# A change to a kernel

A Trainium2 kernel in raw Bass. Each change is traced through the code before it is run; then its result is given, and at the end why.

## The inputs

The reference program's inputs, by name, type and shape:

~~~text
L0_attn_a_x: float32 [2, 1024, 512]
L0_attn_a_w_in: float32 [2560, 512]
L0_attn_a_w_out: float32 [512, 512]
L0_attn_b_Wq1: float32 [512, 512]
L0_attn_b_Wq2: float32 [512, 512]
L0_attn_b_Wk: float32 [512, 512]
L0_attn_b_Wv: float32 [512, 512]
L0_attn_b_Wlam: float32 [512, 16]
L0_attn_b_Wo: float32 [512, 512]
L0_ffn_w_gate_up: float32 [4096, 512]
L0_ffn_w_proj: float32 [512, 2048]
~~~

## The kernel

This version passes the check below. Parts that the changes do not touch are left out, as marked.

~~~python
from contextlib import ExitStack
import concourse.bass as bass
from concourse import mybir
F32 = mybir.dt.float32
F32R = mybir.dt.float32r
BF16 = mybir.dt.bfloat16
F16 = mybir.dt.float16
ALU = mybir.AluOpType
ACT = mybir.ActivationFunctionType
AX = mybir.AxisListType
ds = bass.ds
P = 128
D = 512
NB, S = 2, 1024
NT = NB * S
BLK = 512
NBLK = NT // BLK
TPB = BLK // P
KT = D // P
HEADS, HD = 16, 32
CH = 64
NCH = BLK // CH
HID = 4 * D
MT = HID // P
GROUP = 64
FLOOR = 1e-6
LN_EPS = 1e-5
RMS_EPS = 1.1920928955078125e-07
UP = 1024.0
class Steps:
    def __init__(self, eng, sem, per=0, before=0, turn=0):
        self.eng, self.sem, self.per, self.before, self.turn, self.k = eng, sem, per, before, turn, 0
    def did(self, ins):
        ins.then_inc(self.sem, 1)
        self.k += 1
        return ins
    def value(self):
        return self.before + self.turn * self.per + self.k
    def settle(self):
        self.eng.wait_ge(self.sem, self.value())
class Norm:
    def __init__(self, nc, ctx, tag, core, rows=None):
        sem = lambda n: ctx.enter_context(nc.semaphore(f"{tag}_{n}"))
        sb = lambda n, w, dt=F32: ctx.enter_context(nc.sbuf_tensor(f"{tag}_{n}", [P, w], dt))
        self.core = core
        self.stats_seen = sem("stats_seen")
        self.var_ready, self.root_ready = sem("var_ready"), sem("root_ready")
        self.rows_ready, self.turned, self.high_stored, self.stored = (
            sem("rows_ready"), sem("turned"), sem("high_stored"), sem("stored"))
        self.stats, self.mv = sb("stats", TPB * 6), sb("mv", TPB * 2)
        self.var, self.root, self.inv = sb("var", TPB), sb("root", TPB), sb("inv", TPB)
        self.rows = rows or [sb(f"rows{i}", D) for i in range(2)]
# ... lines 53 to 80 left out
    def half(self, blk, which, t):
        h = self.core["hT16"]
        return h[:, ds(blk * (2 * KT * BLK) + which * KT * BLK, KT * BLK)].rearrange(
            "p (k t) -> p k t", k=KT)[:, :, t * P:(t + 1) * P]
    def bank(self, t):
        return self.core["norm_banks"][t % 2][:, :].rearrange("p (k t) -> p k t", k=KT)
    def act(self, eng, blk, turn, split):
        eng.wait_ge(self.var_ready, turn + 1)
        eng.activation(self.root[:, :], self.var[:, :], ACT.Sqrt).then_inc(self.root_ready, 1)
        for t in range(TPB):
            eng.wait_ge(self.turned, turn * TPB + t + 1)
            if split:
                eng.activation(self.half(blk, 0, t), self.bank(t), ACT.Copy).then_inc(self.high_stored, 1)
            else:
                h = self.core["hT"][:, ds(blk * (KT * BLK), KT * BLK)].rearrange(
                    "p (k t) -> p k t", k=KT)[:, :, t * P:(t + 1) * P]
                eng.activation(h, self.bank(t), ACT.Copy).then_inc(self.stored, 1)
    def pe(self, eng, turn):
        for t in range(TPB):
            eng.wait_ge(self.rows_ready, turn * TPB + t + 1)
            if t >= 2:
                eng.wait_ge(self.stored, turn * TPB + t - 1)
            for k in range(KT):
                last = eng.transpose(self.bank(t)[:, k, :], self.rows[t % 2][:, k * P:(k + 1) * P],
                                     self.core["ident"][:, :])
            last.then_inc(self.turned, 1)
NAMES = ("q", "k", "v", "a", "g")
COL = {n: i * D for i, n in enumerate(NAMES)}
NSTEP = NBLK * KT
NP = 3
PIECES = NSTEP * NP
DEPTH = 3
HPQ = TPB * (P // HD)
NORMS = [("in", 0, -9), ("in", 1, 0), ("in", 2, 1), ("mid", 0, 4), ("in", 3, 5), ("mid", 1, 8), ("mid", 2, 12),
         ("mid", 3, NSTEP)]
NORM_NTH = {(kind, blk): g for g, (kind, blk, _) in enumerate(NORMS)}
STATS_IN = {at: g for g, (_, _, at) in enumerate(NORMS)}
ROOT_IN = {at + 1: g for g, (_, _, at) in enumerate(NORMS)}
TURN_IN = {at + 2: g for g, (_, _, at) in enumerate(NORMS)}
OUT_IN = {KT * (i + 1): i for i in range(NBLK - 1)}
TURN_USES = []
# ... lines 122 to 127 left out
def lows_by(g, t):
    return sum(TPB for n, (kind, _, _) in enumerate(NORMS) if kind == "mid" and n < g) + t + 1
class FeedForward:
    def __init__(self, nc, ctx, tag, core, mem, out=None):
        sem = lambda n: ctx.enter_context(nc.semaphore(f"{tag}_{n}"))
        self.core, self.out, self.W, self.hT = core, out, core["W"], core["hT16"]
        self.h, self.hi, self.lo, self.sg, self.sq, self.acc, self.rinv = mem
        self.made_up, self.gated, self.hidden, self.squared, self.sq_added = (
            sem("made_up"), sem("gated"), sem("hidden"), sem("squared"), sem("sq_added"))
        self.summed, self.rooted, self.scaled, self.high, self.low = (
            sem("summed"), sem("rooted"), sem("scaled"), sem("high"), sem("low"))
        self.down, self.added, self.vec = sem("down"), sem("added"), sem("s_vec")
        self.halves_read = sem("halves_read")
        self.bank = core["banks"]
    def down_bank(self, j, t):
        return self.bank[t if j == NBLK - 1 else TPB + t]
# ... lines 144 to 160 left out
    def sum_squares(self, pe, i):
        pe.wait_ge(self.sq_added, i * MT + MT)
        pe.wait_ge(self.hidden, i * MT + MT)
        pe.matmul(self.bank[2], self.core["ones"][:, :], self.acc, start=True, stop=True).then_inc(self.summed, 1)
    def finish(self, pe, j, following=None, between=lambda m: None):
        for m in range(MT):
            pe.wait_ge(self.high, j * MT + m + 1)
            pe.wait_ge(self.low, j * MT + m + 1)
            if m == 0:
                if j == NBLK - 1:
                    pe.wait_ge(self.rooted, NBLK)
                    pe.wait_ge(self.hidden, NBLK * MT)
                elif j:
                    pe.wait_ge(self.added, j * TPB)
            for t in range(TPB):
                for half, src in enumerate((self.hi, self.lo)):
                    last = pe.matmul(self.down_bank(j, t), src[:, m * BLK + t * P:m * BLK + (t + 1) * P],
                                     self.W[:, KT * 2 * HID + m * D:KT * 2 * HID + (m + 1) * D],
                                     start=(m + half == 0), stop=(m == MT - 1 and half == 1))
                if m == MT - 1:
                    last.then_inc(self.down, 1)
            if m < MT - 1:
                last.then_inc(self.halves_read, 1)
            if m == 1 and following is not None:
                self.sum_squares(pe, following)
            between(m)
    def gate(self, act, i, m):
        n = i * MT + m
        act.wait_ge(self.made_up, n + 1)
        if n >= 2:
            act.wait_ge(self.hidden, n - 1)
        act.activation(self.sg[m % 2], self.bank[m % 2 * 2], ACT.Silu, scale=1.0 / UP).then_inc(self.gated, 1)
    def square(self, act, i, m):
        n = i * MT + m
        act.wait_ge(self.hidden, n + 1)
        if n >= 2:
            act.wait_ge(self.sq_added, n - 1)
        act.activation(self.sq[m % 2], self.h[:, m * BLK:(m + 1) * BLK], ACT.Square).then_inc(self.squared, 1)
    def root(self, act, i):
        act.wait_ge(self.summed, i + 1)
        if i:
            act.wait_ge(self.scaled, i * MT)
        act.activation(self.rinv, self.bank[2], ACT.Sqrt, bias=self.core["eps_up"][:, 0:1],
                       scale=1.0 / (HID * UP * UP)).then_inc(self.rooted, 1)
    def high_half(self, act, i, m):
        act.wait_ge(self.scaled, i * MT + m + 1)
        if i and m < MT - 1:
            act.wait_ge(self.halves_read, (i - 1) * (MT - 1) + m + 1)
        elif i:
            act.wait_ge(self.down, i * TPB)
        act.activation(self.hi[:, m * BLK:(m + 1) * BLK], self.h[:, m * BLK:(m + 1) * BLK],
                       ACT.Copy).then_inc(self.high, 1)
    def gates(self, act, i, between=lambda m: None):
        for m in range(MT):
            self.gate(act, i, m)
            if m:
                self.square(act, i, m - 1)
            between(m)
        self.square(act, i, MT - 1)
    def add_square(self, dve, i, m):
        n = i * MT + m
        dve.wait_ge(self.squared, n + 1)
        if m == 0:
            if i:
                dve.wait_ge(self.summed, i)
            dve.tensor_copy(self.acc, self.sq[0]).then_inc(self.sq_added, 1)
        else:
            dve.wait_ge(self.sq_added, n)
            dve.tensor_tensor(self.acc, self.acc, self.sq[m % 2], ALU.add).then_inc(self.sq_added, 1)
    def hidden_unit(self, dve, i, m):
        dve.wait_ge(self.gated, i * MT + m + 1)
        dve.scalar_tensor_tensor(self.h[:, m * BLK:(m + 1) * BLK], self.bank[m % 2 * 2 + 1], 1.0 / UP,
                                 self.sg[m % 2], ALU.mult, ALU.mult).then_inc(self.hidden, 1)
    def hidden_units(self, dve, i, between=lambda m: None):
        for m in range(MT):
            self.hidden_unit(dve, i, m)
            if m:
                self.add_square(dve, i, m - 1)
            between(m)
        self.add_square(dve, i, MT - 1)
    def invert(self, dve, i):
        dve.wait_ge(self.rooted, i + 1)
        dve.reciprocal(self.rinv, self.rinv).then_inc(self.vec, 1)
        dve.wait_ge(self.vec, i + 1)
    def scale(self, dve, i, m):
        hm = self.h[:, m * BLK:(m + 1) * BLK]
        dve.tensor_tensor(hm, hm, self.rinv, ALU.mult).then_inc(self.scaled, 1)
    def low_half(self, dve, i, m):
        a, b = m * BLK, (m + 1) * BLK
        dve.wait_ge(self.high, i * MT + m + 1)
        dve.tensor_tensor(self.lo[:, a:b], self.h[:, a:b], self.hi[:, a:b], ALU.subtract).then_inc(self.low, 1)
    def halves(self, dve, i):
        self.invert(dve, i)
        for m in range(MT + 1):
            if m < MT:
                self.scale(dve, i, m)
            if m:
                self.low_half(dve, i, m - 1)
    def first_halves_and_second_block(self, dve):
        self.invert(dve, 0)
        for m in range(MT + 1):
            if m < MT:
                self.scale(dve, 0, m)
            if m:
                self.low_half(dve, 0, m - 1)
                dve.wait_ge(self.low, m)
                self.hidden_unit(dve, 1, m - 1)
            if m > 1:
                self.add_square(dve, 1, m - 2)
        self.add_square(dve, 1, MT - 1)
    def add(self, dve, j, t):
        xt = self.core["x"][:, (j * TPB + t) * D:(j * TPB + t + 1) * D]
        dve.scalar_tensor_tensor(xt, self.down_bank(j, t), 1.0 / UP, xt, ALU.mult, ALU.add).then_inc(self.added, 1)
    def adds(self, dve, j):
        for t in range(TPB):
            dve.wait_ge(self.down, j * TPB + t + 1)
            self.add(dve, j, t)
def phase_second(nc, core, out):
    with ExitStack() as ctx:
        sb = lambda n, w, dt=F32: ctx.enter_context(nc.sbuf_tensor("f2_" + n, [P, w], dt))
# ... lines 281 to 284 left out
        quarter_loaded = [ctx.enter_context(nc.semaphore(f"f2_quarter_loaded{q}")) for q in range(4)]
        down_loaded, stored = ctx.enter_context(nc.semaphore("f2_down_loaded")), ctx.enter_context(
            nc.semaphore("f2_stored"))
        W = core["W"]
# ... lines 289 to 291 left out
            def weights(m):
                if m % 4 == 0:
                    pe.wait_ge(quarter_loaded[m // 4], 32)
# ... lines 295 to 320 left out
        def _(dve):
            ff.hidden_units(dve, 0)
            ff.first_halves_and_second_block(dve)
            for i in range(1, NBLK):
                ff.halves(dve, i)
                ff.adds(dve, i - 1)
                if i + 1 < NBLK:
                    ff.hidden_units(dve, i + 1)
            ff.adds(dve, NBLK - 1)
# ... lines 330 to 332 left out
        def _(sp):
            for q in range(4):
                for part in range(2):
                    cols = slice(part * HID + q * D, part * HID + (q + 1) * D)
                    sp.dma_start(gu[:, :, cols], gu_dram[:, :, cols]).then_inc(quarter_loaded[q], 16)
            sp.dma_start(W[:, KT * 2 * HID:], core["W_dram"][:, KT * 2 * HID:]).then_inc(down_loaded, 16)
            for i in range(NBLK):
                sp.wait_ge(ff.added, i * TPB + TPB)
                sp.dma_start(out[i * BLK:(i + 1) * BLK, :].rearrange("(t p) d -> p t d", p=P),
                             core["x"][:, i * TPB * D:(i + 1) * TPB * D].rearrange("p (t d) -> p t d", t=TPB)
                             ).then_inc(stored, 16)
            sp.wait_ge(stored, 16 * NBLK)
LAST = NORM_NTH["mid", NBLK - 1]
FULL = {j: len(NORMS) + j for j in range(NBLK - 1)}
def phase_first(nc, core, x_in, w_inT, w_outT, w_guT, w_pT, wq1, wq2, wk):
    with ExitStack() as ctx:
        sem = lambda n: ctx.enter_context(nc.semaphore("a_" + n))
        sb = lambda n, w, dt=F32: ctx.enter_context(nc.sbuf_tensor("a_" + n, [P, w], dt))
# ... lines 351 to 381 left out
        tanhed, sigmoided, v_kept, g_kept, y_ready = (
            sem("tanhed"), sem("sigmoided"), sem("v_kept"), sem("g_kept"), sem("y_ready"))
        out_done, out_added = sem("out_done"), sem("out_added")
        w_abs, w_sign, group_summed = sem("w_abs"), sem("w_sign"), sem("group_summed")
        scaled, hits, made = sem("scaled"), sem("hits"), sem("made")
# ... lines 387 to 393 left out
        def ring(s, j):
            return bank[(5 * s + j) % 4]
        def row_of(g, t):
            if g == 0:
                return yT[:, t * BLK:(t + 1) * BLK]
            return (t1, t2, prefix, a_sb)[t][:, :]
        def turn_bank(g, t):
            at = 4 + t if g >= LAST else 6 + t % 2
            return bank[at].rearrange("p (k t) -> p k t", k=KT)
        def out_bank(i, t):
            return bank[4 + t if i == NBLK - 1 else 6 + t % 2]
        def of(g):
            return NORMS[g][:2] if g < len(NORMS) else ("full", g - len(NORMS))
        def half(blk, which, t):
            at = (2 * blk + which) * KT * BLK
            return h16[:, at:at + KT * BLK].rearrange("p (k t) -> p k t", k=KT)[:, :, t * P:(t + 1) * P]
        def whole(blk, t):
            return core["hT"][:, blk * KT * BLK:(blk + 1) * KT * BLK].rearrange(
                "p (k t) -> p k t", k=KT)[:, :, t * P:(t + 1) * P]
        def x_tile(blk, t):
            return x[:, (blk * TPB + t) * D:(blk * TPB + t + 1) * D]
        @block.sync
        def _(sp):
            def rows(i, t0, t1, to):
                sp.dma_start(x[:, (i * TPB + t0) * D:(i * TPB + t1) * D].rearrange("p (t d) -> p t d", t=t1 - t0),
                             x_in[i * BLK + t0 * P:i * BLK + t1 * P, :].rearrange("(t p) d -> p t d", p=P)
                             ).then_inc(to, 16)
            def column(c, n, to):
                at = COL[n] + c * P
                sp.dma_start(win[:, :].rearrange("p (k n) -> p k n", k=KT)[:, :, at:at + P],
                             w_inT.rearrange("(k p) n -> p k n", p=P)[:, :, at:at + P]).then_inc(to, 16)
# ... lines 425 to 435 left out
            first_weights(sp, core, wq1, wq2, wk)
            sp.wait_ge(made, PIECES)
            sp.dma_start(core["W_dram"], W[:, :]).then_inc(w_stored, 16)
            sp.wait_ge(w_stored, 16)
        @block.tensor
        def _(pe):
            def free(use):
                n = TURN_USES.index(use)
                before = [u for u in TURN_USES[:n] if u[2] % 2 == use[2] % 2]
                if before:
                    kind, g, t = before[-1]
                    if kind == "out":
                        pe.wait_ge(out_added, g * TPB + t + 1)
                    elif NORMS[g][0] == "in":
                        pe.wait_ge(kept, g * TPB + t + 1)
                    else:
                        pe.wait_ge(low_kept, lows_by(g, t))
            def turn(g, t):
                if g < LAST:
                    free(("norm", g, t))
                elif g == LAST:
                    pe.wait_ge(out_added, (NBLK - 1) * TPB + t + 1)
                else:
                    pe.wait_ge(ff.added, (g - len(NORMS)) * TPB + t + 1)
                pe.wait_ge(rows_ready, g * TPB + t + 1)
                for k in range(KT):
                    last = pe.transpose(turn_bank(g, t)[:, k, :], row_of(g, t)[:, k * P:(k + 1) * P],
                                        core["ident"][:, :])
                last.then_inc(turned, 1)
            def output(i, t):
                if i < NBLK - 1:
                    free(("out", i, t))
                if t == 0:
                    pe.wait_ge(wo_loaded, 16)
                    pe.wait_ge(y_ready, (i + 1) * KT)
                for k in range(KT):
                    last = pe.matmul(out_bank(i, t), yT[:, k * BLK + t * P:k * BLK + (t + 1) * P],
                                     wout[:, k * D:(k + 1) * D], start=(k == 0), stop=(k == KT - 1))
                last.then_inc(out_done, 1)
            def project(s, j):
                i, c = divmod(s, KT)
                name = NAMES[j]
                if i == 0:
                    if c == 0:
                        pe.wait_ge(w_loaded[name], 16)
                    elif j == 0:
                        pe.wait_ge(column_loaded[c], 16 * 5)
                if c == 0 and j == 0:
                    pe.wait_ge(kept, (NORM_NTH["in", i] + 1) * TPB)
                if j == 4:
                    pe.wait_ge(act_took, 3 * s + 1)
                elif s:
                    if j == 0:
                        pe.wait_ge(dve_took, 2 * s - 1)
                    elif j == 1:
                        pe.wait_ge(act_took, 3 * s - 1)
                    elif j == 2:
                        pe.wait_ge(dve_took, 2 * s)
                    else:
                        pe.wait_ge(act_took, 3 * s)
                for k in range(KT):
                    at = k * 5 * D + COL[name] + c * P
                    last = pe.matmul(ring(s, j), win[:, at:at + P],
                                     core["hT"][:, (i * KT + k) * BLK:(i * KT + k + 1) * BLK],
                                     start=(k == 0), stop=(k == KT - 1))
                last.then_inc(proj_done, 1)
            def group(n):
                pe.wait_ge(w_abs, n + 1)
                if n:
                    pe.wait_ge(scaled, n)
                pe.matmul(bank[5], core["groupones"][:, :], wabs[n % DEPTH], start=True,
                          stop=True).then_inc(group_summed, 1)
            def head_squares(s):
                pe.wait_ge(squared, s + 1)
                if s:
                    pe.wait_ge(q_scaled, s)
                for t in range(TPB):
                    heads = P // HD
                    last = pe.matmul(bank[4][:, t * heads:(t + 1) * heads], qq[:, t * P:(t + 1) * P],
                                     head_cols[:, :], start=True, stop=True)
                last.then_inc(sq_summed, 1)
            def spread(s):
                pe.wait_ge(spread_root, s + 1)
                for t in range(TPB):
                    last = pe.transpose(bank[4][:, t * P:(t + 1) * P], qq[:, t * P:(t + 1) * P], core["ident"][:, :])
                last.then_inc(spread_done, 1)
            pe.wait_ge(ident_ready, 1)
            for t in range(TPB):
                turn(0, t)
            pe.wait_ge(const_ready, 1)
            for s in range(NSTEP):
                project(s, 0)
                group(NP * s)
                project(s, 1)
                head_squares(s)
                project(s, 2)
                group(NP * s + 1)
                if s in OUT_IN:
                    for t in (0, 1):
                        output(OUT_IN[s], t)
                if s in TURN_IN:
                    for t in (0, 1):
                        turn(TURN_IN[s], t)
                project(s, 3)
                spread(s)
                if s in OUT_IN:
                    for t in (2, 3):
                        output(OUT_IN[s], t)
                if s in TURN_IN:
                    for t in (2, 3):
                        turn(TURN_IN[s], t)
                project(s, 4)
                group(NP * s + 2)
            def weights(m):
                if m < 2:
                    pe.wait_ge(dve_took, 2 * NSTEP - 1 + m)
                    pe.wait_ge(act_took, 3 * NSTEP - 1 + m)
                if m % 4 == 0:
                    pe.wait_ge(made, NP * (NSTEP - KT + 2 + m // 8) + m // 4 % 2 + 1)
            def gated_rest(m):
                if 3 <= m < 7:
                    output(NBLK - 1, m - 3)
                if 10 <= m < 14:
                    turn(LAST, m - 10)
            def turn_block(j):
                def between(m):
                    if m in (7, 9, 11, 13):
                        turn(FULL[j], (m - 7) // 2)
                return between
            pe.wait_ge(low_kept, TPB)
            ff.up(pe, 0, weights=weights, between=gated_rest)
            ff.sum_squares(pe, 0)
            pe.wait_ge(low_kept, 2 * TPB)
            ff.up(pe, 1)
            pe.wait_ge(made, PIECES)
            ff.finish(pe, 0, following=1)
            pe.wait_ge(low_kept, 3 * TPB)
            ff.up(pe, 2, between=turn_block(0))
            pe.wait_ge(kept, (FULL[0] + 1) * TPB)
            ff.finish(pe, 1, following=2)
            pe.wait_ge(low_kept, 4 * TPB)
            ff.up(pe, 3, between=turn_block(1))
            pe.wait_ge(kept, (FULL[1] + 1) * TPB)
            ff.finish(pe, 2, following=3)
            ff.finish(pe, 3, between=turn_block(2))
        @block.scalar
        def _(act):
            def load(n):
                s, j = divmod(n, NP)
                i, c = divmod(s, KT)
                if j < 2:
                    src = w_guT[i * P:(i + 1) * P, (2 * c + j) * D:(2 * c + j + 1) * D]
                else:
                    src = w_pT[(i * KT + c) * P:(i * KT + c + 1) * P, :]
                act.dma_start(stage[n % 2], src).then_inc(piece_loaded[n % 2], 16)
            def piece(n):
                act.wait_ge(piece_loaded[n % 2], 16 * (n // 2 + 1))
                if n >= DEPTH:
                    act.wait_ge(made, n - DEPTH + 1)
                act.activation(wabs[n % DEPTH], stage[n % 2], ACT.Abs).then_inc(w_abs, 1)
                act.activation(sign[n % DEPTH], stage[n % 2], ACT.Sign).then_inc(w_sign, 1)
                if n + 2 < PIECES:
                    act.wait_ge(w_sign, n + 1)
                    load(n + 2)
            def root(g):
                act.wait_ge(var_ready, g + 1)
                act.activation(dev[g % 2][:, :], var[g % 2][:, :], ACT.Sqrt).then_inc(root_ready, 1)
            def keep(g, t):
                kind, blk = of(g)
                act.wait_ge(turned, g * TPB + t + 1)
                act.activation(half(blk, 0, t) if kind == "mid" else whole(blk, t), turn_bank(g, t),
                               ACT.Copy).then_inc(kept, 1)
            load(0)
            load(1)
            root(0)
            act.preload_act_table_set("sigmoid_and_others")
            for t in range(TPB):
                keep(0, t)
            act.wait_ge(const_ready, 1)
            for s in range(NSTEP):
                piece(NP * s)
                act.wait_ge(proj_done, 5 * s + 1)
                if s:
# ... lines 619 to 624 left out
                act.activation(ring(s, 1), ring(s, 1), ACT.Tanh).then_inc(tanhed, 1)
                piece(NP * s + 1)
                act.wait_ge(proj_done, 5 * s + 3)
                if s >= 2:
# ... lines 629 to 643 left out
                act.activation(ring(s, 3), ring(s, 3), ACT.Sigmoid, bias=core["two"][:, 0:1]).then_inc(sigmoided, 1)
                piece(NP * s + 2)
                if s in TURN_IN:
                    for t in (2, 3):
# ... lines 648 to 654 left out
            def gated_rest(m):
                if m == 8:
                    root(LAST)
                if 11 <= m < 15:
                    keep(LAST, m - 11)
            def keep_block(j):
                def between(m):
                    if m == 2:
                        root(FULL[j])
                    if m in (8, 10, 12, 14):
                        keep(FULL[j], (m - 8) // 2)
                return between
            ff.gates(act, 0, between=gated_rest)
            ff.root(act, 0)
            act.wait_ge(made, PIECES)
            for m in range(MT):
                ff.gate(act, 1, m)
                if m:
                    ff.square(act, 1, m - 1)
                ff.high_half(act, 0, m)
            ff.square(act, 1, MT - 1)
            for i in range(1, NBLK):
                ff.root(act, i)
                for m in range(MT):
                    ff.high_half(act, i, m)
                if i + 1 < NBLK:
                    ff.gates(act, i + 1, between=keep_block(i - 1))
            root(FULL[2])
            for t in range(TPB):
                keep(FULL[2], t)
        @block.gpsimd
        def _(pool):
            pool.memset(core["ident"][:, :], 0.0).then_inc(zeroed, 1)
            pool.wait_ge(zeroed, 1)
            pool.affine_select(out=core["ident"][:, :], in_=core["ident"][:, :], compare_op=ALU.not_equal,
                               fill=1.0, base=0, pattern=[[-1, P]], channel_multiplier=1).then_inc(ident_ready, 1)
            pool.memset(core["ones"][:, :], 1.0).then_inc(zeroed, 1)
            p = Steps(pool, gp)
            for n in range(PIECES):
                s, j = divmod(n, NP)
                i, c = divmod(s, KT)
                b = n % DEPTH
                pool.wait_ge(hits, n + 1)
                pool.wait_ge(w_sign, n + 1)
                p.did(pool.tensor_tensor(sc[b], sc[b], wabs[b], ALU.subtract))
                p.settle()
                p.did(pool.tensor_tensor(sc[b], sc[b], wabs[b], ALU.add))
                p.settle()
                p.did(pool.tensor_tensor(hit[b], hit[b], sc[b], ALU.mult))
                p.settle()
                if j < 2:
                    at = i * HID * 2 + (2 * c + j) * D
                else:
                    at = KT * 2 * HID + (i * KT + c) * D
                pool.tensor_tensor(W[:, at:at + D], hit[b], sign[b], ALU.mult).then_inc(made, 1)
        @block.vector
        def _(dve):
            v = Steps(dve, vec)
            did, settle = v.did, v.settle
            did(dve.memset(core["groupones"][:, :], 0.0))
            did(dve.memset(head_cols[:, :], 0.0))
            settle()
            for g in range(P // GROUP):
                did(dve.memset(core["groupones"][g * GROUP:(g + 1) * GROUP, g * GROUP:(g + 1) * GROUP], 1.0))
            for g in range(P // HD):
                did(dve.memset(head_cols[g * HD:(g + 1) * HD, g:g + 1], 1.0))
            did(dve.memset(core["two"][:, :], 2.0))
            did(dve.memset(core["eps_up"][:, :], RMS_EPS / (UP * UP)))
            did(dve.memset(a_first[:, :], 0.0))
            settle()
            dve.sem_inc(const_ready, 1)
            def normal_stats(g):
                kind, blk = of(g)
                b = g % 2
                for t in range(TPB):
                    if g == 0:
                        dve.wait_ge(first_loaded[t], 16)
                    elif kind == "in" and t == 0:
                        dve.wait_ge(x_loaded[blk], 16)
                    did(dve.bn_stats(stats[b][:, 6 * t:6 * t + 6], x_tile(blk, t)))
                settle()
                for t in range(TPB):
                    did(dve.bn_aggr(mv[b][:, 2 * t:2 * t + 2], stats[b][:, 6 * t:6 * t + 6]))
                settle()
                did(dve.tensor_scalar(var[b][:, :], mv[b][:, 1:2 * TPB:2], LN_EPS,
                                      1.0 / (UP * UP) if kind == "mid" else 1.0, ALU.add, ALU.mult))
                settle()
                dve.sem_inc(var_ready, 1)
            def normal_rows(g):
                _, blk = of(g)
                b = g % 2
                dve.wait_ge(root_ready, g + 1)
                did(dve.reciprocal(inv[b][:, :], dev[b][:, :]))
                settle()
                for t in range(TPB):
                    dve.tensor_scalar(row_of(g, t), x_tile(blk, t), mv[b][:, 2 * t:2 * t + 1], inv[b][:, t:t + 1],
                                      ALU.subtract, ALU.mult).then_inc(rows_ready, 1)
            def keep_low(g, t):
                kind, blk = of(g)
                if kind == "mid":
                    dve.wait_ge(kept, g * TPB + t + 1)
                    dve.tensor_tensor(half(blk, 1, t), turn_bank(g, t), half(blk, 0, t),
                                      ALU.subtract).then_inc(low_kept, 1)
            def add_out(i, t):
                dve.wait_ge(out_done, i * TPB + t + 1)
                dve.tensor_tensor(x_tile(i, t), x_tile(i, t), out_bank(i, t), ALU.add).then_inc(out_added, 1)
            def quantise(n):
                b = n % DEPTH
                dve.wait_ge(group_summed, n + 1)
                if n >= DEPTH:
                    dve.wait_ge(made, n - DEPTH + 1)
                dve.tensor_scalar(sc[b], bank[5], 1.0 / GROUP, 1e-8, ALU.mult, ALU.max).then_inc(scaled, 1)
                dve.wait_ge(scaled, n + 1)
                dve.scalar_tensor_tensor(hit[b], sc[b], 257.0 / 512, wabs[b],
                                         ALU.mult, ALU.is_lt).then_inc(hits, 1)
            def finish(s):
                i, c = divmod(s, KT)
                vc = v_sb[s % 2]
                dve.wait_ge(q_scaled, s + 1)
                did(dve.tensor_tensor(t1[:, :], prefix[:, :], t2[:, :], ALU.mult))
                settle()
                did(dve.tensor_tensor(t1[:, :], t1[:, :], vc, ALU.subtract))
                settle()
                dve.wait_ge(g_kept, s + 1)
                did(dve.tensor_tensor(t1[:, :], t1[:, :], g_sb, ALU.mult))
                settle()
                if i and c == 0:
                    dve.wait_ge(out_done, i * TPB)
                if s < KT:
                    dve.wait_ge(turned, TPB)
                dve.tensor_tensor(yT[:, c * BLK:(c + 1) * BLK], t1[:, :], vc, ALU.add).then_inc(y_ready, 1)
                dve.wait_ge(y_ready, s + 1)
            normal_stats(0)
            normal_rows(0)
            for s in range(NSTEP):
                i, c = divmod(s, KT)
                if s:
                    finish(s - 1)
                g = TURN_IN.get(s)
                if g is not None:
                    normal_rows(g)
                quantise(NP * s)
                dve.wait_ge(sq_summed, s + 1)
                did(dve.tensor_scalar(mean[:, :], bank[4][:, 0:HPQ], 1.0 / HD, RMS_EPS, ALU.mult, ALU.add))
                settle()
                if s:
                    dve.wait_ge(spread_root, s)
                dve.reciprocal(inv_q[:, :], mean[:, :]).then_inc(inv_ready, 1)
                if g is not None:
                    dve.wait_ge(turned, g * TPB + 1)
                dve.wait_ge(tanhed, s + 1)
                dve.wait_ge(v_kept, s + 1)
                did(dve.scalar_tensor_tensor(t1[:, :], ring(s, 1), 1.0 / FLOOR, v_sb[s % 2], ALU.mult, ALU.mult))
                settle()
                dve.sem_inc(dve_took, 1)
                quantise(NP * s + 1)
                if s in OUT_IN:
                    for t in (0, 1):
                        add_out(OUT_IN[s], t)
                if g is not None:
                    for t in (0, 1):
                        keep_low(g, t)
                    dve.wait_ge(turned, g * TPB + TPB)
                dve.wait_ge(sigmoided, s + 1)
                did(dve.tensor_scalar(a_first[:, 0:BLK:CH], ring(s, 3)[:, 0:BLK:CH], 0.6, 0.9995, ALU.max, ALU.min))
                did(dve.tensor_scalar(a_sb[:, :], ring(s, 3), 0.6, 0.9995, ALU.max, ALU.min))
                settle()
                dve.sem_inc(dve_took, 1)
                did(dve.tensor_tensor_scan(prefix[:, :], a_sb[:, :], a_first[:, :], 0.0, ALU.mult, ALU.max))
                settle()
                did(dve.scalar_tensor_tensor(t1[:, :], prefix[:, :], FLOOR, t1[:, :], ALU.min, ALU.mult))
                settle()
                dve.wait_ge(spread_done, s + 1)
                dve.tensor_tensor(prefix[:, :], bank[4], q_sb[:, :], ALU.mult).then_inc(q_scaled, 1)
                start = carry[:, c:c + 1] if i % (NBLK // NB) else 0.0
                did(dve.tensor_tensor_scan(t2[:, :], a_sb[:, :], t1[:, :], start, ALU.mult, ALU.add))
                settle()
                did(dve.tensor_copy(carry[:, c:c + 1], t2[:, BLK - 1:BLK]))
                if s in OUT_IN:
                    for t in (2, 3):
                        add_out(OUT_IN[s], t)
                if g is not None:
                    for t in (2, 3):
                        keep_low(g, t)
                quantise(NP * s + 2)
                if s in STATS_IN:
                    normal_stats(STATS_IN[s])
            finish(NSTEP - 1)
            def gated_rest(m):
                if 4 <= m < 8:
                    add_out(NBLK - 1, m - 4)
                if m == 7:
                    dve.wait_ge(out_added, NBLK * TPB)
                    normal_stats(LAST)
                if m == 9:
                    normal_rows(LAST)
                if 11 <= m < 15:
                    keep_low(LAST, m - 11)
            def norm_block(j):
                def between(m):
                    if m == 0:
                        dve.wait_ge(ff.added, (j + 1) * TPB)
                        normal_stats(FULL[j])
                    if m == 3:
                        dve.wait_ge(turned, FULL[j] * TPB)
                        normal_rows(FULL[j])
                return between
            ff.hidden_units(dve, 0, between=gated_rest)
            ff.first_halves_and_second_block(dve)
            for i in range(1, NBLK):
                ff.halves(dve, i)
                ff.adds(dve, i - 1)
                if i + 1 < NBLK:
                    ff.hidden_units(dve, i + 1, between=norm_block(i - 1))
            dve.wait_ge(ff.added, 3 * TPB)
            normal_stats(FULL[2])
            dve.wait_ge(turned, FULL[2] * TPB)
            normal_rows(FULL[2])
CQ = S // BLK
QT = S // P
HPT = P // HD
HT = HEADS // HPT
SCALE = 1.0 / HD ** 0.5
TURNS = NB * HT
UNITS = 2 * TURNS
STEPS = [(c, kt) for c in range(CQ) for kt in range(TPB * (c + 1))]
NS = len(STEPS)
ROWS = [(0, 0), (1, 0), (2, 0), (3, 0), (4, 0), (4, 1), (5, 0), (5, 1), (6, 0), (6, 1), (7, 0), (7, 1)]
NR = len(ROWS)
assert NR == NS
LEAD = NR + 2
HEAD_AT = [0, 2, 1, 3]
CHUNK_LAST = [max(s for s in range(NS) if STEPS[s][0] == c) for c in range(CQ)]
def step_width(s):
    c, kt = STEPS[s]
    return max(kt * P - c * BLK, 0)
PARTS = {"k": KT, "q": KT, "v": KT}
FIRST_HALF = {(0, 0): "k0", (2, 1): "den1", (3, 0): "k1", (5, 1): "den0", (6, 0): "q0", (8, 0): "q1", (10, 1): "neg0"}
SECOND_HALF = {(0, 0): "q0", (2, 1): "den1", (3, 0): "q1", (5, 1): "den0", (6, 0): "v0", (8, 0): "v1", (10, 1): "neg0"}
OUT_AT = [{9: 2, 11: 3}, {10: 0, 11: 1}]
FILL_BEFORE_ROWS = (0, 4)
NORM_AT = {(3, 0): 0, (4, 0): 1, (6, 0): 2, (7, 0): 3}
INVERT_AT = {3: (1, 0), 4: (1, 1), 6: (0, 0), 7: (0, 1)}
TAKE_AT = {5: 1, 8: 0}
def job_from(u, i, place):
    r, w = divmod(u, 2)
    name = (SECOND_HALF if w else FIRST_HALF).get((i, place), "none0")
    kind, n, last = name[:-1], int(name[-1]), r == TURNS - 1
    if last and (i, place) in NORM_AT:
        return ("norm", w, NORM_AT[i, place])
    if kind == "k" and not last:
        return ("k", r + 1, n)
    if kind == "q" and not last:
        return ("q", r + 1, w, n)
    if kind == "den" and u >= n:
        return ("den", u - n, n)
    if kind == "neg" and u + 1 < UNITS:
# ... lines 912 to 915 left out
PROLOGUE = [("k", 0, 0), ("k", 0, 1), ("q", 0, 0, 0), ("q", 0, 0, 1),
            ("late", 0), ("late", 1), ("late", 2), ("late", 3), ("lam",), ("q", 0, 1, 0), ("q", 0, 1, 1), ("v", 0, 0), ("v", 0, 1), ("v", 0, 2),
            ("neg", 0), ("v", 0, 3)]
PROLOGUE_BANKS = [4, 5, 6, 7] + [6, 7] * 6
PROLOGUE_AFTER_ROW = {0: [4, 5], 1: [6, 7], 2: [8], 3: [9], 5: [10], 6: [11], 8: [12], 9: [13], 11: [14], 13: [15]}
EPILOGUE = [("den", UNITS - 1, 1)]
EPILOGUE_BANKS = [7]
PLACES = [(u, i, place) for u in range(UNITS) for i in range(NS) for place in range(2)]
PART_AT, ENDING, STEADY = {}, {}, []
# ... lines 925 to 933 left out
JOBS = PROLOGUE + STEADY + EPILOGUE
JOB_BANK = PROLOGUE_BANKS + [7] * len(STEADY) + EPILOGUE_BANKS
NTH = {job: n for n, job in enumerate(JOBS)}
assert len(NTH) == len(JOBS) == len(JOB_BANK)
ON_DVE = [job[0] in ("norm", "neg") for job in JOBS]
FREED_BY_DVE = [sum(ON_DVE[:n + 1]) for n in range(len(JOBS))]
FREED_BY_ACT = [n + 1 - FREED_BY_DVE[n] for n in range(len(JOBS))]
LAST_ON_BANK = [max([m for m in range(n) if JOB_BANK[m] == JOB_BANK[n]], default=None) for n in range(len(JOBS))]
def row_in(u, i):
    n = u * NS + i + LEAD
    return divmod(n, NR) if n < UNITS * NR else None
def out_in(u, i):
    r, w = divmod(u, 2)
    return (r - 1 + w, OUT_AT[w][i]) if i in OUT_AT[w] and r + w else None
OUTS = [(r, two) for r in range(TURNS) for two in range(QT // 2)]
PAIR_USES = [("row", *divmod(n, NR), a) for n in range(LEAD) for a in range(2)]
# ... lines 950 to 957 left out
PAIR_NTH = {use: n for n, use in enumerate(PAIR_USES)}
def summed_by(u, s):
    return sum(1 for t in range(NS) if STEPS[t][1]) * u + sum(1 for t in range(s + 1) if STEPS[t][1])
def first_weights(sp, core, wq1, wq2, wk):
    by_rows = lambda w: w.rearrange("(k p) n -> p k n", p=P)[:, :, 0:P]
    own = lambda i: core["lent"][:, i * BLK:(i + 1) * BLK].rearrange("p (k n) -> p k n", k=KT)
    sp.dma_start(own(0), by_rows(wk)).then_inc(core["lent_loaded"][0], 16)
    for w, src in enumerate((wq1, wq2)):
        for j in range(HPT):
            sp.dma_start(own(1 + w)[:, :, j * HD:(j + 1) * HD],
                         by_rows(src)[:, :, HEAD_AT[j] * HD:(HEAD_AT[j] + 1) * HD]
                         ).then_inc(core["lent_loaded"][1 + w], 16)
def phase_attention(nc, core, wq1, wq2, wk, wv, wlam, wo):
    with ExitStack() as ctx:
        sem = lambda n: ctx.enter_context(nc.semaphore("b_" + n))
        sb = lambda n, w, dt=F32: ctx.enter_context(nc.sbuf_tensor("b_" + n, [P, w], dt))
# ... lines 974 to 993 left out
        lam_dram = nc.dram_tensor("lam_rows", [HEADS, NT], F32).ap()
# ... lines 995 to 1004 left out
        y_copied, y_ready, inverted, taken = sem("y_copied"), sem("y_ready"), sem("inverted"), sem("taken")
        out_done, out_added = sem("out_done"), sem("out_added")
        turn_ready, high_kept = sem("turn_ready"), sem("high_kept")
        early_var, early_root = sem("early_var"), sem("early_root")
# ... lines 1009 to 1016 left out
        def strip(tile, j, lo, hi):
            return tile[j * HD:(j + 1) * HD, lo:hi]
        def heads(tile):
            return tile[:, :].rearrange("p (j q) -> p j q", j=HPT)
        def pair_banks(use):
            at = PAIR_NTH[use] % 3 * 2
            return core["psum"][:, at * BLK:(at + 2) * BLK].rearrange("p (j q) -> p j q", j=2)
        def held(u, s):
            c, kt = STEPS[s]
            if kt == 0:
                return heads(total[(u * CQ + c) % 2])
            return heads(prob[(summed_by(u, s) - 1) % 2])
        @block.sync
        def _(sp):
            def by_rows(w, h):
                return w.rearrange("(k p) n -> p k n", p=P)[:, :, h * P:(h + 1) * P]
            def key_weights(r):
                sp.dma_start(wk_sl[r % 2][:, :].rearrange("p (k n) -> p k n", k=KT),
                             by_rows(wk, r % HT)).then_inc(wk_loaded[r % 2], 16)
            def query_weights(r, w):
                dst = wq_sl[w][r % 2][:, :].rearrange("p (k n) -> p k n", k=KT)
                src = by_rows((wq1, wq2)[w], r % HT)
                for j in range(HPT):
                    sp.dma_start(dst[:, :, j * HD:(j + 1) * HD],
                                 src[:, :, HEAD_AT[j] * HD:(HEAD_AT[j] + 1) * HD]).then_inc(wq_loaded[w][r % 2], 16)
            def out_weights(r):
                sp.dma_start(wo_sl[r % 2][:, :], wo[r % HT * P:(r % HT + 1) * P, :]).then_inc(
                    wo_loaded[r % 2], 16)
# ... lines 1045 to 1058 left out
            for r in range(TURNS):
# ... lines 1060 to 1071 left out
                if 2 <= r + 1 < TURNS:
                    sp.wait_ge(out_added, OUTS.index((r, 0)))
                    out_weights(r + 1)
        @block.tensor
        def _(pe):
            def free(n):
                m = LAST_ON_BANK[n]
                if m is not None:
                    if ON_DVE[m]:
                        pe.wait_ge(fill_added, FREED_BY_DVE[m])
                    else:
                        pe.wait_ge(fill_copied, FREED_BY_ACT[m])
            def project(weights, r, c, k, to):
                at = ((r // HT * CQ + c) * KT + k) * BLK
                return pe.matmul(to, weights[:, k * P:(k + 1) * P], hT[:, at:at + BLK],
                                 start=(k == 0), stop=(k == KT - 1))
# ... lines 1088 to 1143 left out
            def fill_all(job):
                for part in range(PARTS.get(job[0], 1)):
                    fill(job, part)
            def take_pair(use):
                n = PAIR_NTH[use]
                if n >= 3:
                    kind, u, s, a = PAIR_USES[n - 3]
                    if kind == "row":
                        pe.wait_ge(row_max, (u * NR + s) * 2 + a + 1)
                    elif kind == "out":
                        pe.wait_ge(out_added, OUTS.index((u, s)) + 1)
                    else:
                        pe.wait_ge(exped, (u * NS + s) * 2 + a + 1)
                return pair_banks(use)
# ... lines 1158 to 1176 left out
            def output(r, two):
                to = take_pair(("out", r, two, 0))
                if two == 0:
                    pe.wait_ge(wo_loaded[r % 2], 16 * (r // 2 + 1))
                pe.wait_ge(y_ready, 4 * r + 3 + two // 2)
                for j in range(2):
                    t = 2 * two + j
                    last = pe.matmul(to[:, j], yT[r % 2][:, t * P:(t + 1) * P], wo_sl[r % 2][:, :],
                                     start=True, stop=True)
                last.then_inc(out_done, 1)
# ... lines 1187 to 1301 left out
            def weigh_out(u, c):
                k = u * CQ + c
                act.wait_ge(weighed, u * NS + CHUNK_LAST[c] + 1)
                if k >= 2:
                    act.wait_ge(y_ready, k - 1)
                act.activation(y_part[k % 2][:, :], bank[6][:, :], ACT.Copy).then_inc(y_copied, 1)
# ... lines 1308 to 1344 left out
        def _(pool):
# ... lines 1346 to 1349 left out
            def spread(u):
                pool.wait_ge(fill_added, FREED_BY_DVE[NTH[("neg", u)]])
                for c in range(CQ):
                    pool.tensor_tensor(
                        bias[u % 2][:, c * BLK:(c + 1) * BLK].rearrange("p (t q) -> p t q", t=TPB),
                        negT[:, :].unsqueeze(1).to_broadcast([P, TPB, P]),
                        select[:, c * TPB:(c + 1) * TPB].unsqueeze(2).to_broadcast([P, TPB, P]),
                        ALU.mult).then_inc(bias_ready, 1)
            def add_up(u, s):
                c, kt = STEPS[s]
                off, g, n = step_width(s), u * NS + s, summed_by(u, s)
                pool.wait_ge(exped, 2 * g + 2)
                if kt == 1:
                    pool.wait_ge(weighed, g)
                if n > 1:
                    pool.wait_ge(summed, n - 1)
                acc = heads(total[(u * CQ + c) % 2])[:, :, off:BLK]
                pool.tensor_tensor(acc, acc, held(u, s)[:, :, off:BLK], ALU.add).then_inc(summed, 1)
            def take(u, c):
# ... lines 1369 to 1374 left out
                if not w:
                    if r >= 2:
                        pool.wait_ge(out_added, OUTS.index((r - 1, 0)))
                    pool.tensor_tensor(yc, part, rden[k % 2][:, :], ALU.mult).then_inc(y_ready, 1)
                else:
# ... lines 1380 to 1400 left out
        def _(dve):
# ... lines 1402 to 1420 left out
            def row(u, n):
                qt, kc = ROWS[n]
                width = min(BLK, (qt + 1) * P - kc * BLK)
                for a in range(2):
                    dve.wait_ge(row_done, (u * NR + n) * 2 + a + 1)
                    dve.tensor_reduce(
                        maxima[u % 2][:, :].rearrange("p (h q c) -> p h q c", h=HPT, q=QT)[:, 2 * a:2 * a + 2, qt, kc],
                        pair_banks(("row", u, n, a))[:, :, 0:width], AX.X, ALU.max).then_inc(row_max, 1)
            def negate(u):
                dve.wait_ge(row_max, (u + 1) * 2 * NR)
                if u:
                    dve.wait_ge(filled, NTH[("neg", u - 1)] + 1)
                part_of = neg2[:, :].rearrange("p (h n q) -> p n h q", h=HPT, n=4)
                for n in range(3):
                    v.did(dve.tensor_reduce(part_of[:, n], maxima[u % 2][:, :].rearrange(
                        "p (h q c) -> p h q c", h=HPT, q=QT), AX.X, ALU.max, negate=True))
                v.settle()
                dve.sem_inc(neg_ready, 1)
# ... lines 1439 to 1451 left out
            def finish(job):
                n = NTH[job]
                if job[0] == "neg":
                    split(job)
                    return
                src = bank[JOB_BANK[n]]
                _, blk, t = job
                dve.wait_ge(high_kept, blk * TPB + t + 1)
                dve.tensor_tensor(norm.half(blk, 1, t), src.rearrange("p (k t) -> p k t", k=KT),
                                  norm.half(blk, 0, t), ALU.subtract).then_inc(fill_added, 1)
            def invert(u, c, half):
                k = u * CQ + c
                if half == 0:
                    dve.wait_ge(fill_copied, FREED_BY_ACT[NTH[("den", u, c)]])
                for q in (2 * half, 2 * half + 1):
                    cols = slice(q * P, (q + 1) * P)
                    last = dve.reciprocal(rden[k % 2][:, cols], rden[k % 2][:, cols])
                last.then_inc(inverted, 1)
            def add_out(r, two):
                n, (b, h) = OUTS.index((r, two)), divmod(r, HT)
                if h:
                    dve.wait_ge(out_added, n + 1 - QT // 2)
                dve.wait_ge(out_done, n + 1)
                at = (b * QT + 2 * two) * D
                xt = x[:, at:at + 2 * D].rearrange("p (j d) -> p j d", j=2)
                dve.tensor_tensor(xt, xt, pair_banks(("out", r, two, 0)), ALU.add).then_inc(out_added, 1)
            def early_stats(part):
                if part == 0:
                    dve.wait_ge(out_added, OUTS.index((HT, 0)))
                for t in (2 * part, 2 * part + 1):
                    v.did(dve.bn_stats(e_stats[:, 6 * t:6 * t + 6], x[:, t * D:(t + 1) * D]))
# ... lines 1483 to 1491 left out
            def early_turn(blk, t):
                n = blk * TPB + t
                if n == 0:
                    dve.wait_ge(early_root, 1)
                    v.did(dve.reciprocal(e_inv[:, :], e_root[:, :]))
                    v.settle()
                if n >= 2:
                    dve.wait_ge(filled, NTH[("norm", *divmod(n - 2, TPB))] + 1)
                dve.tensor_scalar(early_rows[t % 2][:, :], x[:, n * D:(n + 1) * D], e_mv[:, 2 * n:2 * n + 1],
                                  e_inv[:, n:n + 1], ALU.subtract, ALU.mult).then_inc(turn_ready, 1)
# ... lines 1502 to 1547 left out
            for two in (2, 3):
                add_out(TURNS - 1, two)
            dve.wait_ge(out_added, len(OUTS))
            nper = 10
            for turn in range(CQ):
                nv = Steps(dve, nvec, per=nper, turn=turn)
                norm.dve(nv, CQ + turn, turn, True)
def build(nc, x, w_inT, w_outT, wq1, wq2, wk, wv, wlam, wo, w_guT, w_pT, out):
    nc.disable_value_cache = True
    with ExitStack() as ctx:
        sb = lambda n, w, dt=F32: ctx.enter_context(nc.sbuf_tensor(n, [P, w], dt))
        core = {
            "x": sb("x", NT // P * D), "hT": sb("hT", KT * NT),
            "ident": sb("ident", P), "ones": sb("ones", P),
            "groupones": sb("groupones", P, BF16),
            "two": sb("two", 1), "eps_up": sb("eps_up", 1),
        }
        core["hT16"] = core["hT"][:, :].bitcast(F16)
        core["psum"] = ctx.enter_context(nc.psum_tensor("psum", [P, 8 * BLK], F32))
# ... lines 1567 to 1569 left out
        core["W_dram"] = nc.dram_tensor("ternary", wide, BF16).ap()
        lent_width = 3 * BLK
        core["lent"] = sb("lent", lent_width)[:, :]
        core["lent_loaded"] = [ctx.enter_context(nc.semaphore(f"lent_loaded{i}")) for i in range(3)]
        with nc.sbuf_tensor("W", wide, BF16) as core["W"]:
            phase_first(nc, core, x, w_inT, w_outT, w_guT, w_pT, wq1, wq2, wk)
        phase_attention(nc, core, wq1, wq2, wk, wv, wlam, wo)
        with nc.sbuf_tensor("W2", wide, BF16) as core["W"]:
# ... lines 1578 to 1591 left out
def kernel(**inputs):
# ... lines 1593 to 1598 left out
    args = [nc.dram_tensor(n, v.shape, _mybir.dt.from_np(v.dtype), kind="ExternalInput").ap()
            for n, v in arrays.items()]
    out = nc.dram_tensor("out", (NT, D), F32, kind="ExternalOutput").ap()
# ... lines 1602 to 1605 left out
~~~

## The check

Each version is built for the chip and then run in the instruction-level simulator with its race detector on. The run must end, and the outputs must be finite and agree with the reference within bounds. A version can fail by a data race, a semaphore race, a deadlock, NaN or inf, wrong values, a read of memory that it has not written, or a refusal by the build. The simulator fills memory that was never written with NaN and refuses most reads of bytes that still belong to an earlier tile. The race detector takes semaphore waits and drains, with what follows from them, as order. Queue order serves between TensorE's matmuls and transposes, except in the row-tile case below; on another engine it does not order a compute instruction's write after an earlier compute instruction's read, whatever the distance. It also counts as data races, when nothing orders them, two engines on one PSUM bank and 32-partition quadrant, reads included; two matmuls from different row tiles of one tiling mode into one bank and quadrant; and two Pool instructions in which different Q7 cores both read or both write the same 16 partitions, the cores being counted from each operand's start partition. A wait on an engine's compute instruction covers its earlier compute instructions. Most reads of SBUF or PSUM bytes last written under another tensor's name are refused, padding included.

## Change 1, to the kernel above

~~~diff
--- before.py
+++ after.py
@@ -525,11 +525,12 @@
             pe.wait_ge(const_ready, 1)
             for s in range(NSTEP):
                 project(s, 0)
-                group(NP * s)
+                if s:
+                    group(NP * s - 1)
                 project(s, 1)
                 head_squares(s)
+                group(NP * s)
                 project(s, 2)
-                group(NP * s + 1)
                 if s in OUT_IN:
                     for t in (0, 1):
                         output(OUT_IN[s], t)
@@ -538,6 +539,7 @@
                         turn(TURN_IN[s], t)
                 project(s, 3)
                 spread(s)
+                group(NP * s + 1)
                 if s in OUT_IN:
                     for t in (2, 3):
                         output(OUT_IN[s], t)
@@ -545,7 +547,7 @@
                     for t in (2, 3):
                         turn(TURN_IN[s], t)
                 project(s, 4)
-                group(NP * s + 2)
+            group(PIECES - 1)
             def weights(m):
                 if m < 2:
                     pe.wait_ge(dve_took, 2 * NSTEP - 1 + m)
@@ -726,6 +728,8 @@
             def normal_stats(g):
                 kind, blk = of(g)
                 b = g % 2
+                if kind == "mid":
+                    dve.wait_ge(out_added, (blk + 1) * TPB)
                 for t in range(TPB):
                     if g == 0:
                         dve.wait_ge(first_loaded[t], 16)
@@ -793,13 +797,15 @@
                 g = TURN_IN.get(s)
                 if g is not None:
                     normal_rows(g)
-                quantise(NP * s)
+                if s:
+                    quantise(NP * s - 1)
                 dve.wait_ge(sq_summed, s + 1)
                 did(dve.tensor_scalar(mean[:, :], bank[4][:, 0:HPQ], 1.0 / HD, RMS_EPS, ALU.mult, ALU.add))
                 settle()
                 if s:
                     dve.wait_ge(spread_root, s)
                 dve.reciprocal(inv_q[:, :], mean[:, :]).then_inc(inv_ready, 1)
+                quantise(NP * s)
                 if g is not None:
                     dve.wait_ge(turned, g * TPB + 1)
                 dve.wait_ge(tanhed, s + 1)
@@ -807,7 +813,6 @@
                 did(dve.scalar_tensor_tensor(t1[:, :], ring(s, 1), 1.0 / FLOOR, v_sb[s % 2], ALU.mult, ALU.mult))
                 settle()
                 dve.sem_inc(dve_took, 1)
-                quantise(NP * s + 1)
                 if s in OUT_IN:
                     for t in (0, 1):
                         add_out(OUT_IN[s], t)
@@ -824,6 +829,7 @@
                 settle()
                 did(dve.scalar_tensor_tensor(t1[:, :], prefix[:, :], FLOOR, t1[:, :], ALU.min, ALU.mult))
                 settle()
+                quantise(NP * s + 1)
                 dve.wait_ge(spread_done, s + 1)
                 dve.tensor_tensor(prefix[:, :], bank[4], q_sb[:, :], ALU.mult).then_inc(q_scaled, 1)
                 start = carry[:, c:c + 1] if i % (NBLK // NB) else 0.0
@@ -836,9 +842,9 @@
                 if g is not None:
                     for t in (2, 3):
                         keep_low(g, t)
-                quantise(NP * s + 2)
                 if s in STATS_IN:
                     normal_stats(STATS_IN[s])
+            quantise(PIECES - 1)
             finish(NSTEP - 1)
             def gated_rest(m):
                 if 4 <= m < 8:
~~~

### Trace

1. Hunks, in order.
 - PE loop, first hunk: `group(NP * s)` moves behind `head_squares(s)`, and `group(NP * s - 1)` enters behind `project(s, 0)` for s>0. This touches bank 5, `w_abs`, `scaled` and `group_summed`.
 - PE: `group(NP * s + 1)` moves behind `spread(s)`, and `group(PIECES - 1)` follows the loop.
 - `normal_stats`: a wait on `out_added` for "mid".
 - DVE: `quantise(3s-1)` goes before `mean`, `quantise(3s)` after `inv_q`, `quantise(3s+1)` before the `spread_done` wait, and `quantise(47)` before `finish(15)`. This touches bank 5, `sc`, `hit`, `scaled` and `hits`.

2. Do both engines visit pieces in the same order? At s=0 PE runs group(0), group(1) and DVE runs quantise(0), quantise(1). At s=1 both run 2,3,4; at s=15 both run 44,45,46; then 47. None is skipped or doubled, so `group_summed >= n+1` and `scaled >= n` stay exact.

3. Bank 5: `pe.wait_ge(scaled, n)` holds each matmul until quantise(n-1) has read the bank, and DVE waits on `group_summed`. Could block 3's output collide there? `out_bank(3, 1)` is bank 5. `output` at t=0 waits `y_ready` 16 from `finish(15)`, issued after quantise(47). A wait on a DVE instruction covers its earlier ones, so that read is covered.

4. Can ACT stall? `piece(n)` waits `made >= n-2`.
 - Step 0: pieces 0, 1, 2 wait for nothing.
 - Step 1: piece 3 needs made 1 (quantise 0); piece 4 needs made 2 (quantise 1, step 0); piece 5 needs made 3, from quantise(2) early in DVE step 1. That needs group(2) after `project(1, 0)` and piece 2 from ACT step 0.
 - Step 15: piece 47 needs made 45, from quantise(44), early in DVE step 15. No cycle in the printed waits; the ACT lines between pieces are partly left out.

5. PE against DVE, middle trip s=6 (mid 0 turn, g=3). DVE: finish(5), rows, quantise(17), mean, `inv_q`, quantise(18), then `turned` 13. PE: project 0, group(17), project 1, squares, group(18), project 2, turns 0 and 1. DVE then does keep_low 0 and 1 and waits `turned` 16 before quantise(19). Does PE need quantise(19) before turns 2 and 3? group(19) waits `scaled` 19, given by quantise(18), and `w_abs` 20, from piece 19, whose `made` 17 comes from quantise(16) in step 5. The turns' `free` needs low_kept of tiles 0 and 1, already issued. No cycle.

6. Output step s=4: DVE does add_out 0 and 1 before quantise(13). PE issues group(13) after spread, needing `scaled` 13 from quantise(12) and `w_abs` 14 from piece 13, then outputs 2 and 3, whose `free` needs `out_added` 1 and 2. DVE adds 2 and 3 later. `q_scaled` 5 follows quantise(13), and only `head_squares(5)` needs it. Closed.

7. Removing quantise(3s+2) before the stats strips a wait between `add_out` writing x and `bn_stats` reading it. The Trainium skill's Vector page says the drain does not make such a same-engine read safe. The added wait asks 4 at s=4, 8 at s=8, 12 at s=12 and 16 for LAST; each is exactly the adds issued by then, so it orders the read and can be met.

8. Other same-engine hazards on DVE. The `mean` rewrite follows many settles after the old reciprocal. `t1` is written after `y_ready` of finish(s-1) and, on turn steps, after `turned`. `prefix` was settled before quantise(3s+1). The `carry` copy, unsettled, is followed by finish(s), whose first settle covers it before `t2` is rewritten or `carry` reread. With quantise gone at s=0, `normal_rows(0)` is followed by `mean`, a disjoint buffer.

9. Buffers of depth 3: quantise(n) rewrites `sc[b]` and `hit[b]` after `made >= n-2`, so Pool has finished piece n-3. ACT rewrites `wabs[b]` after the same count, which follows hits and group_summed of n-3.

10. Ring banks: `dve_took` increments still follow settle after reads of `ring(s, 1)` and `ring(s, 3)`; quantise does not touch those banks. The reciprocal of `inv_q` still waits `spread_root`.

11. Tail: group(47) needs `scaled` 47 (quantise 46, step 15) and `w_abs` 48. `weights` asks made 43, 44, 46 and 47 at m=0, 4, 8 and 12, all reachable without piece 47's count; output at m=3 needs finish(15), behind quantise(47), whose group is already issued. The aliases in `mem` are left out; PE still passes `scaled` 47 before `ff.up`, as it did before.

12. Weighing: no fault found. The riskiest access is `bn_stats` on x right after `add_out`, closed by `dve.wait_ge(out_added, (blk + 1) * TPB)`; next is bank 5 at the tail, closed by `y_ready`. What remains is in the unseen ACT lines. The version is expected to pass.

Verdict before the run: it passes the check (chance of passing: 88 in 100).

### Result

The version passed the check. It also gave the right result on a Trainium2 chip.

## Why change 1 passed

A near version failed with a data race:

~~~text
RaceCondition: Single-core race (core 0)
READ(x) without proper synchronization with prior op WRITE(x) which is DVE instruction #150, but this READ is only synchronized with DVE instructions through #148.
Prior Instruction I-5018 : DVE TensorTensor wait:S[a_out_done]>=3 out=[dt.float32@x_set+1024:[[8192, 128], [1, 512]]] in=[dt.float32@x_set+1024:[[8192, 128], [1, 512]], dt.float32@psum_set+3072:[[4096, 128], [1, 512]]] op=AluOpType.add  update:S[a_out_added]++1
Current Instruction I-5023 : DVE BNStats out=[dt.float32@a_stats1_set+12:[[24, 128], [1, 6]]] in=[dt.float32@x_set+1024:[[8192, 128], [1, 512]]]  update:S[a_s_vec]++1
~~~

From that version to this one:

~~~diff
--- before.py
+++ after.py
@@ -729,4 +729,6 @@
                 kind, blk = of(g)
                 b = g % 2
+                if kind == "mid":
+                    dve.wait_ge(out_added, (blk + 1) * TPB)
                 for t in range(TPB):
                     if g == 0:
~~~

The weakest spot is `x` on DVE. In step s=4, `add_out` for tiles 2 and 3 of block 0 is followed by `normal_stats(3)`, which reads those tiles with `bn_stats`. In the kernel above, `quantise(NP * s + 2)` stood between them. Its `dve.wait_ge(scaled, n + 1)` waited on a later DVE instruction, and so covered the adds. The change moves that call into the next step. The same gap opens at s=8 and s=12. For `LAST`, `dve.wait_ge(out_added, NBLK * TPB)` already stood before the call.

The new line `dve.wait_ge(out_added, (blk + 1) * TPB)` asks 4, 8 and 12 there, exactly the adds issued, so it orders the read and can be met.

The near version lacks only this line. Its message names the pair: I-5018, the third add (`a_out_done` >= 3, `x` at 1024, tile 2), and I-5023, `BNStats` on the same bytes into `a_stats1`. The read was ordered only through DVE #148, while the write is #150.

The deciding rule is in the message and on the Trainium skill's Vector page: DVE issue order and its drain do not make a same-engine read-after-write safe. The piece order stays 0 to 47 on both PE and DVE.

The trace in hindsight. The forecast was right. Step 7 decided it: it saw the removed wait, the unordered read of `x`, and the line that restores the order, with 4, 8 and 12 correct.

Step 6 is false in "only `head_squares(5)` needs it": `finish(4)` also waits for `q_scaled` 5 through `dve.wait_ge(q_scaled, s + 1)`. That wait comes after its producer on DVE, so it can be met.

Steps 5 and 6 took the predecessors in `free` from `TURN_USES`, whose filling is left out. Step 4 left the ACT lines between pieces open; the completed run settles that no deadlock arises there. Step 11 left the aliases in `mem` open; the pass shows no conflict that the check detects.

To carry over. When a call is moved out from between a DVE write and a later DVE read, look for the wait inside that call which covered the write, and confirm that an explicit drain, or another wait that covers the write with a count already issued, takes its place.
